# A change to a kernel

A Trainium2 kernel in raw Bass. Each change is traced through the code before it is run; then its result is given, and at the end why.

## The inputs

From the reference program:

~~~python
kernel_name = 'mk_xattn_ffn_d1_seqx_r8_f8f17d'
~~~

The reference program's inputs, by name, type and shape:

~~~text
x: float32 [2, 256, 256]
ctx_512: float32 [2, 512, 64]
L0_xattn_Wq: float32 [2048, 256]
L0_xattn_w_kc_q: float32 [16, 128, 192]
L0_xattn_w_kc_kv: float32 [16, 128, 64]
L0_xattn_W_qr: float32 [16, 192, 64]
L0_xattn_W_kr: float32 [16, 64, 64]
L0_xattn_Wo: float32 [256, 2048]
L0_ffn_gate_weight: float32 [32, 256]
L0_ffn_e_score_correction_bias: float32 [32]
L0_ffn_w1: float32 [32, 128, 256]
L0_ffn_w3: float32 [32, 128, 256]
L0_ffn_w2: float32 [32, 256, 128]
L0_ffn_ws1: float32 [128, 256]
L0_ffn_ws3: float32 [128, 256]
L0_ffn_ws2: float32 [256, 128]
~~~

## The kernel

This version passes the check below. Parts that the changes do not touch are left out, as marked.

~~~python
from contextlib import ExitStack
import numpy as np
import concourse.bass as bass
from concourse import mybir
ALU = mybir.AluOpType
ACT = mybir.ActivationFunctionType
AX = mybir.AxisListType
F32 = mybir.dt.float32
F32R = mybir.dt.float32r
U32 = mybir.dt.uint32
P = 128
B, S, D = 2, 256, 256
L, DC = 512, 64
H, K, R, CQ = 16, 128, 64, 192
T = B * S
TT = T // P
ND = D // P
LC = L // P
HALF = CQ // 2
E, G, GE, TOPG, TOPK, I = 32, 4, 8, 2, 4, 128
# ... lines 21 to 23 left out
NG = H // HG
NPG = HG // 2
NP = H // 2
NQT = 3
TAIL = 2 * HALF - P
WM = HG * (D + CQ)
WG = NPG * NQT * P + NPG * P
WN = HG * (DC + D)
WGRP = WM + WG + WN
ORDER_0 = ("M0", "M1", "A0", "B0", "C0", "G0", "M2", "M3", "R2", "A1", "B1", "C1", "G1", "P2", "N0", "N1")
ORDER = ("M0", "M1", "A0", "B0", "G0", "C0", "M2", "M3", "A1", "B1", "R2", "C1", "G1", "P2", "N0", "N1")
USES = len(ORDER)
TILES = H * B * (S // P)
TPG = TILES // NG
WE = 2 * ND * I + D
# ... lines 39 to 44 stand in the diff
    P + 3 * E + BLK + NK, P + 4 * E + BLK + NK
C_OV, C_END = C_END, C_END + E
# ... lines 47 to 53 stand in the diff
        def sem(name):
            return stack.enter_context(nc.semaphore(name))
        x_sb = sb("x_sb", [P, TT, D])
        xn = sb("xn", [P, TT, D])
        xnT = sb("xnT", [P, 2, ND, T], F32R)
        nmat = sb("nmat", [P, NP, D])
        rope = sb("rope", [P, NQT, 2, S])
        rtmp = sb("rtmp", [P, 6, T])
# ... lines 62 to 64 left out
        pT = sb("pT", [P, 2, 2, LC, S], F32R)
        ctmp = sb("ctmp", [P, 2, S])
        ctT = sb("ctT", [P, NP, T])
# ... lines 68 to 70 left out
        ident = sb("ident", [P, P])
        iota = sb("iota", [P, E])
# ... lines 73 to 96 left out
        pick = sb("pick", [P, NK])
        picki = sb("picki", [P, NK], U32)
        pickr = sb("pickr", [P, 2, NK], U32)
        vals = sb("vals", [P, NK])
        topw = sb("topw", [P, 2, TT, TOPK])
        over = sb("over", [P, 3, E])
        found = sb("found", [P, E])
        idx = sb("idx", [P, 2, NU], U32)
        eo = sb("eo", [P, E], U32)
# ... lines 106 to 111 stand in the diff
        def sb_early(name, shape, dt=F32):
            return early.enter_context(nc.sbuf_tensor(name, shape, dt))
        wring = sb_early("wring", [P, 2 * WGRP])
        msplit = sb_early("msplit", [P, SPL_M * 2 * WE], F32R)
        abuf = sb_early("abuf", [P, 2, NQT + 1, T])
        roped = sb_early("roped", [P, NPG, NQT, T])
        qsp = sb_early("qsp", [P, 4, 2, T], F32R)
# ... lines 119 to 121 left out
        bank = [stack.enter_context(nc.psum_tensor(f"bank{i}", [P, 512], F32)) for i in range(8)]
        work = bank[0:2]
        s_ps = bank[2:5]
        t_ps = bank[5:7]
        pv_ps = bank[7]
        r_ps = bank[3:5]
        o_ps = bank[0:2]
        lgT_ps = bank[7][:, 0:P]
        g_ps = bank[6][:, 0:P]
        sh_ps = bank[0:2]
        sy_ps = (bank[2], bank[5])
        rank_ps = bank[6][:, 0:TT * E]
        base_ps = bank[3][:, 0:E]
        incl_ps = bank[3][0:E, E:2 * E]
# ... lines 136 to 144 stand in the diff
        def wq(g, i, dc):
            a = half_of(g) + i * (D + CQ) + dc * P
            return wring[:, a:a + P]
        def wkcq(g, i):
            a = half_of(g) + i * (D + CQ) + D
# ... lines 150 to 164 left out
        rt_flat = rtmp[:, :, :].rearrange("p a t -> p (a t)")
        w_shared = rt_flat[:, 0:WE]
        xT_f = kvr[:, :, :, :].rearrange("p n a c -> p (n a c)").rearrange("p (d t) -> p d t", d=ND)
        lgT = masked[:, :, :].rearrange("p t e -> p (t e)")
        eq_v = prob[:, 0, :]
        sh_s, sh_g = prob[:, 1, :], prob[:, 2, :]
        ct_flat = ctT[:, :, :].rearrange("p n t -> p (n t)")
        one_st, one_ov = ct_flat[:, 0:T], ct_flat[:, T:2 * T]
        one_r = ct_flat[:, 2 * T:4 * T].rearrange("p (i r) -> p i r", r=BLK)
        sel_a, sel_b, em_a = ct_flat[:, 4 * T:5 * T], ct_flat[:, 5 * T:6 * T], ct_flat[:, 6 * T:6 * T + T // 2]
        xg = rope[:, :, :, :].rearrange("p k a s -> p (k a) s")
        xTu = nmat[:, 0:XS, :].rearrange("p r (d q) -> p r d q", d=ND)
        yu = nmat[:, XS:XS + YS, :]
        kv_flat = kv[:, :, :].rearrange("p n c -> p (n c)")
# ... lines 179 to 184 stand in the diff
        pad_row, val_row = moe[:, C_PAD:C_VAL], moe[:, C_VAL:C_TS]
        tri_s, tri_i = moe[0:E, C_TS:C_TI], moe[0:E, C_TI:C_OV]
        probs = [prob[:, 0, :], prob[:, 1, :], prob[:, 2, :], xn[:, 0:2, :].rearrange("p t d -> p (t d)")]
        def pv_of(hb):
            bk = s_ps[1 + hb % 2] if hb >= TILES // 2 - 2 else pv_ps
            return bk[:, (hb % 2) * S:(hb % 2 + 1) * S]
        def f(ap):
            return ap.bitcast(F32)
        d_x = sem("d_x"); d_kv = sem("d_kv"); d_const = sem("d_const"); d_rope = sem("d_rope"); d_gate = sem("d_gate")
        d_wm = [[sem(f"d_wm{i}_{j}") for j in range(HG)] for i in range(2)]
        d_wg = [sem(f"d_wg{i}") for i in range(2)]
        d_wn = [sem(f"d_wn{i}") for i in range(2)]
# ... lines 197 to 203 stand in the diff
        ln_std = sem("ln_std"); ln_mv = sem("ln_mv"); ln_xn = sem("ln_xn")
        kv_roped = sem("kv_roped"); kv_split = sem("kv_split")
        xT_mm = sem("xT_mm"); xT_hi = sem("xT_hi"); xT_lo = sem("xT_lo")
        kT_mm = sem("kT_mm"); kT_hi = sem("kT_hi"); kT_lo = sem("kT_lo")
        wk_full = sem("wk_full"); wk_out = sem("wk_out"); m_lo = sem("m_lo")
        rope_a = sem("rope_a"); rope_p = sem("rope_p")
        q_lo = sem("q_lo")
        s_mm = sem("s_mm"); s_max = sem("s_max"); s_exp = sem("s_exp"); s_inv = sem("s_inv"); s_norm = sem("s_norm")
        t_mm = sem("t_mm"); t_hi = sem("t_hi"); t_lo = sem("t_lo")
        pv_mm = sem("pv_mm"); c_half = sem("c_half"); c_sum = sem("c_sum")
        o_mm = sem("o_mm"); x1_done = sem("x1_done"); x1_stat = sem("x1_stat"); x2_std = sem("x2_std"); x2_mv = sem("x2_mv"); x2_n = sem("x2_n")
        y_mm = sem("y_mm"); y_fa = sem("y_fa"); y_fv = sem("y_fv")
        lgT_mm = sem("lgT_mm"); lgT_ev = sem("lgT_ev"); lg_mm = sem("lg_mm"); lg_sc = sem("lg_sc")
        sh1_mm = sem("sh1_mm"); sh3_mm = sem("sh3_mm"); sh_silu = sem("sh_silu"); sh_gated = sem("sh_gated")
        sh_mm = sem("sh_mm"); sh_sum = sem("sh_sum")
        em_done = sem("em_done"); cnt_mm = sem("cnt_mm"); rank_mm = sem("rank_mm"); ov_done = sem("ov_done")
        base_mm = sem("base_mm"); cmp_done = sem("cmp_done"); eo_mm = sem("eo_mm"); eo_done = sem("eo_done")
        st_done = sem("st_done"); ov_one = sem("ov_one"); r_done = sem("r_done")
        inv_mm = sem("inv_mm"); idx_done = sem("idx_done")
# ... lines 223 to 228 stand in the diff
            {0: "-N0", 1: "-N1", 2: "M0 M1", 4: "A0 B0", 6: "G0 C0 M2", 7: "M3", 9: "A1 B1", 10: "R0 R1", 11: "R2 C1", 12: "G1", 14: "P0", 15: "P1 P2"},
            {0: "-N0", 1: "-N1", 2: "M0 M1", 4: "A0 B0", 6: "G0 C0 M2", 7: "M3", 9: "A1 B1", 10: "R0 R1", 11: "R2 C1", 12: "G1", 14: "P0", 15: "P1 P2"},
            {0: "-N0", 1: "-N1", 3: "O0 O1", 5: "O2 O3", 8: "O4", 10: "O5", 12: "O6", 14: "S0"},
        ]
        def steps(t):
# ... lines 234 to 270 left out
        def _(sp):
            sp.dma_start(x_sb[:, :, :], x).then_inc(d_x, 16)
            def load_group(g, part):
# ... lines 274 to 277 left out
                sp.dma_start(wring[:, half_of(g) + a:half_of(g) + a + n], w_attn[g, :, a:a + n]).then_inc(s, 16)
            load_group(0, "m0")
            sp.dma_start(ident[:, :], ident_in).then_inc(d_const, 16)
            for i in range(1, HG):
                load_group(0, f"m{i}")
            sp.dma_start(kv[:, :, :], ctx_kv).then_inc(d_kv, 16)
            sp.dma_start(kvtab[:, :, :, :], rope_kv).then_inc(d_kv, 16)
            sp.dma_start(rope[:, :, :, :], rope_q).then_inc(d_rope, 16)
# ... lines 286 to 289 left out
            sp.dma_start(gateT[:, :, :], w_gate).then_inc(d_gate, 16)
            sp.dma_start(bias[:, :], gate_bias).then_inc(d_gate, 16)
            sp.dma_start(iota[:, :], iota_in).then_inc(d_gate, 16)
            sp.wait_ge(kv_roped, 1)
            sp.dma_start(moe[:, 0:C_END], moe_c).then_inc(d_moe, 16)
            for g in range(2, NG):
                sp.wait_ge(wk_full, N_DONE[g - 2])
                for part in ("m0", "m1", "m2", "m3", "g", "n"):
                    load_group(g, part)
            def load_expert(e):
                sp.dma_start(wall[:, e * WE:(e + 1) * WE], w_exp[e]).then_inc(d_ws, 16)
            held = 0
            for n, end in enumerate((WGRP, 2 * WGRP, 2 * WGRP + SPL_M * 2 * WE, 2 * WGRP + SPL_M * 2 * WE + 2 * (NQT + 1) * T)):
                if n == 0:
                    sp.wait_ge(wk_full, N_DONE[NG - 2])
                elif n == 1:
                    sp.wait_ge(wk_full, N_DONE[NG - 1])
                elif n == 2:
                    sp.wait_ge(wk_full, max(Q_DONE[NG - 1], N_DONE[NG - 1]))
                else:
                    sp.wait_ge(rope_p, ROPE_V + NQT * (NP - ROPE_V))
                while (held + 1) * WE <= end:
                    load_expert(held)
                    held += 1
            sp.wait_ge(q_lo, NP)
            sp.dma_start(w_shared, w_sh).then_inc(d_sh, 16)
            while (held + 1) * WE <= 2 * WGRP + SPL_M * 2 * WE + 2 * (NQT + 1) * T + NPG * NQT * T:
# ... lines 317 to 329 stand in the diff
                sp.wait_ge(fin, tt + 1)
                sp.dma_start(out[tt * P:(tt + 1) * P, :], x_sb[:, tt, :]).then_inc(d_out, 16)
            sp.wait_ge(d_out, 16 * TT)
        @block.tensor
        def _(pe):
            def split3(out_ap, a_hi, a_lo, b_hi, b_lo, first, last):
                pe.matmul(out_ap, a_hi, b_hi, start=first, stop=False)
                pe.matmul(out_ap, a_hi, b_lo, start=False, stop=False)
                return pe.matmul(out_ap, a_lo, b_hi, start=False, stop=last)
# ... lines 339 to 348 left out
            def step(g, kind, i):
# ... lines 350 to 352 left out
                if kind == "M":
                    pe.wait_ge(d_wm[g % 2][i], 16 * (g // 2 + 1))
                    for dc in range(ND):
                        mm = pe.matmul(work[u % 2][:, dc * CQ:(dc + 1) * CQ], wq(g, i, dc), wkcq(g, i),
                                       start=True, stop=True)
                    mm.then_inc(wk_full, 1)
                elif kind == "G":
                    pe.wait_ge(d_wg[g % 2], 16 * (g // 2 + 1))
                    for k in range(NQT):
                        mm = pe.matmul(work[u % 2][:, k * P:(k + 1) * P], wqrT(g, i, k), wkrT(g, i), start=True, stop=True)
                    mm.then_inc(wk_full, 1)
                elif kind == "N":
                    pe.wait_ge(d_wn[g % 2], 16 * (g // 2 + 1))
                    for k in range(2):
                        mm = pe.matmul(work[u % 2][k * DC:(k + 1) * DC, 0:D], wkv(g, 2 * i + k), woT(g, 2 * i + k),
                                       start=True, stop=True)
                    mm.then_inc(wk_full, 1)
                elif kind in "ABC":
                    k = "ABC".index(kind)
                    pe.wait_ge(m_lo, HG * g + 2 * i + 2)
                    if g == 0:
                        pe.wait_ge(xT_lo, ND)
                    for dc in range(ND):
                        mm = split3(work[u % 2][:, :], m_v[:, 0, dc, i, k, :], m_v[:, 1, dc, i, k, :],
                                    xnT[:, 0, dc, :], xnT[:, 1, dc, :], dc == 0, dc == ND - 1)
                    mm.then_inc(wk_full, 1)
                elif kind in "RP":
# ... lines 380 to 385 left out
                    mm = pe.matmul(work[u % 2][:, :], gmat[:, j, i, :], roped[:, j, i, :],
                                   start=(i == 0), stop=(i == NQT - 1))
                    if i == NQT - 1:
                        mm.then_inc(wk_full, 1)
                elif kind == "X":
                    pe.wait_ge(d_const, 16)
                    for tt in range(TT):
                        pe.wait_ge(ln_xn, tt + 1)
                        for dc in range(ND):
                            mm = pe.transpose(t_ps[dc][:, tt * P:(tt + 1) * P], xn[:, tt, dc * P:(dc + 1) * P], ident[:, :])
                    mm.then_inc(xT_mm, 1)
                elif kind == "K":
                    pe.wait_ge(kv_roped, 1)
                    for n in range(B * LC):
                        mm = pe.transpose(s_ps[n // LC][:, (n % LC) * P:(n % LC + 1) * P],
                                          kvr[:, n, :, :].rearrange("p a c -> p (a c)"), ident[:, :])
                    mm.then_inc(kT_mm, 1)
                elif kind == "O":
# ... lines 404 to 406 left out
                    for tt in range(TT):
                        mm = pe.matmul(o_ps[tt // 2][:, (tt % 2) * D:(tt % 2 + 1) * D], ctT[:, i, tt * P:(tt + 1) * P],
                                       nmat[:, i, :], start=(i == 0 and tt % 2 == 0), stop=(i == NP - 1 and tt % 2 == 1),
                                       skip_group_check=True)
                        if i == NP - 1 and tt % 2 == 1:
                            mm.then_inc(o_mm, 1)
# ... lines 413 to 427 left out
            def transposes(t):
# ... lines 429 to 431 left out
                for lc in range(LC):
                    mm = pe.transpose(t_ps[t % 2][:, lc * P:(lc + 1) * P], probs[t % 4][:, lc * P:(lc + 1) * P],
                                      ident[:, :])
                mm.then_inc(t_mm, 1)
            def attend(hb):
# ... lines 437 to 444 left out
                for n in range(2 * LC):
                    lc, hl = n // 2, n % 2
                    mm = pe.matmul(pv_of(hb), kvs[:, b * LC + lc, :], pT[:, hl, hb % 2, lc, :],
                                   start=(n == 0), stop=(n == 2 * LC - 1))
                mm.then_inc(pv_mm, 1)
# ... lines 450 to 464 left out
            def rows_T(k):
                pe.wait_ge(x2_n, 2 * k + 2)
                for tt in range(2 * k, 2 * k + 2):
                    for dc in range(ND):
                        mm = pe.transpose(r_ps[k][:, (dc * 2 + tt % 2) * P:(dc * 2 + tt % 2 + 1) * P],
                                          xn[:, tt, dc * P:(dc + 1) * P], ident[:, :])
                mm.then_inc(y_mm, 1)
            def logits_T(k):
                for dc in range(ND):
                    for tt in range(2 * k, 2 * k + 2):
                        mm = pe.matmul(lgT_ps[tt * E:(tt + 1) * E, :], gateT[:, dc, :], xT_f[:, dc, tt * P:(tt + 1) * P],
                                       start=(dc == 0), stop=(dc == ND - 1))
# ... lines 477 to 486 stand in the diff
                if u >= 2:
                    pe.wait_ge(gu_done, u - 1)
                for dc in range(ND):
                    for s, w in enumerate((over_w[u], u * WE)):
                        mm = pe.matmul(hu_ps[u % 2][s * BLK:(s + 1) * BLK, 0:2 * I], xTu[:, u % XS, dc, s * BLK:(s + 1) * BLK],
                                       wall[:, bass.ds(w + dc * 2 * I, 2 * I)], start=(dc == 0), stop=(dc == ND - 1))
                        if dc == ND - 1:
# ... lines 494 to 502 stand in the diff
                    pe.wait_ge(sh_sum, TT)
                if u >= 2:
                    pe.wait_ge(yu_ev, u - 1)
# ... lines 506 to 511 stand in the diff
                    mm = pe.matmul(sh_ps[w][:, :], w_shared[:, a:a + I], xT_f[:, dc, :], start=(dc == 0), stop=(dc == ND - 1))
                mm.then_inc(signal, 1)
            for k in range(TT // 2):
                rows_T(k)
            pe.wait_ge(d_gate, 48)
            for k, landed in enumerate((y_fa, y_fv)):
# ... lines 518 to 520 left out
            pe.transpose(g_ps, lgT, ident[:, :]).then_inc(lg_mm, 1)
# ... lines 522 to 527 left out
            for tt in range(TT):
                mm = pe.matmul(cnt_ps, emask[:, tt, :], ones_e, start=(tt == 0), stop=(tt == TT - 1))
            mm.then_inc(cnt_mm, 1)
# ... lines 531 to 534 left out
            mm = pe.matmul(rank_ps, lower, emask[:, :, :].rearrange("p t e -> p (t e)"), start=False, stop=True,
                           skip_group_check=True)
            mm.then_inc(rank_mm, 1)
            pe.wait_ge(ov_done, 1)
            pe.matmul(base_ps, over[0:E, 2, 0:1].to_broadcast([E, P]), tri_s, start=True, stop=True).then_inc(base_mm, 1)
# ... lines 540 to 543 left out
            for tt in range(TT):
                mm = pe.matmul(sy_ps[tt // 2][:, (tt % 2) * D:(tt % 2 + 1) * D], sh_g[:, tt * P:(tt + 1) * P],
                               w_shared[:, 2 * ND * I:2 * ND * I + D], start=True, stop=True)
                if tt % 2 == 1:
                    mm.then_inc(sh_mm, 1)
            pe.wait_ge(eo_done, 1)
            over_w = []
            for u in range(0, NU, 8):
                _, regs = nc.values_load_multi_w_load_instructions(
                    eo[0:1, u:u + 8], [mybir.EngineType.PE], min_val=0, max_val=(E - 1) * WE,
                    skip_runtime_bounds_check_because="VectorE takes the minimum with the last expert just before")
                over_w.extend(regs)
            for k in range(NK):
                if k == 0:
                    pe.wait_ge(ov_one, 1)
                    pe.wait_ge(st_done, 1)
                if k % TOPK == 0:
                    pe.wait_ge(r_done, k // TOPK + 1)
                for s, one in enumerate((one_ov[:, k * E:(k + 1) * E], one_st[:, k * E:(k + 1) * E])):
                    mm = pe.matmul(inv_ps[s * BLK:(s + 1) * BLK, :], one_r[:, k, :], one, start=(k == 0), stop=(k == NK - 1))
# ... lines 564 to 580 stand in the diff
        def _(act):
            act.wait_ge(ln_mv, TT)
            act.activation(std[:, 0:TT, 0], mv[:, 0:TT, 1], ACT.Sqrt, bias=epsc[:, :]).then_inc(ln_std, 1)
            act.activation(warm[:, 0:1], epsc[:, :], ACT.Exp)
            def step(g, kind, i):
# ... lines 586 to 588 left out
                if kind == "M":
# ... lines 590 to 592 left out
                    for dst, _, src in parts[:-1]:
                        act.copy(dst, src)
                    act.copy(parts[-1][0], parts[-1][2]).then_inc(wk_out, 1)
                elif kind == "G":
                    if g >= 1:
                        act.wait_ge(wk_full, use(g - 1, "RP"[i], 2) + 1)
                    act.copy(gmat[:, i, :, :].rearrange("p k n -> p (k n)"), work[u % 2][:, 0:NQT * P]).then_inc(wk_out, 1)
                elif kind == "N":
                    act.copy(nmat[:, NPG * g + i, :], work[u % 2][:, 0:D]).then_inc(wk_out, 1)
                elif kind in "AB":
# ... lines 603 to 605 left out
                    act.copy(abuf[:, i, "AB".index(kind), :], work[u % 2][:, :]).then_inc(wk_out, 1)
                elif kind == "C":
# ... lines 608 to 611 left out
                    act.copy(abuf[TAIL:P, i, 3, :], work[u % 2][0:TAIL, :]).then_inc(wk_out, 1)
                elif kind in "RP" and i == NQT - 1:
# ... lines 614 to 619 left out
                    act.copy(qsp[R:P, p % 4, 1, :], work[u % 2][R:P, :]).then_inc(wk_out, 1)
                elif kind == "X":
                    act.wait_ge(xT_mm, 1)
                    for dc in range(ND):
                        act.copy(xnT[:, 0, dc, :], t_ps[dc][:, :]).then_inc(xT_hi, 1)
                elif kind == "K":
                    act.wait_ge(kT_mm, 1)
                    for n in range(2):
                        act.copy(kdup[:, 0, n * L:(n + 1) * L], s_ps[n][:, :]).then_inc(kT_hi, 1)
# ... lines 629 to 641 left out
            def ctx_half(hb):
# ... lines 643 to 647 left out
                act.copy(ctmp[dst:dst + DC, hb % 2, :], pv_of(hb)[src:src + DC, :]).then_inc(c_half, 1)
# ... lines 649 to 666 left out
            act.copy(xT_f[:, :, 0:2 * P], r_ps[0][:, :].rearrange("p (d q) -> p d q", d=ND)).then_inc(y_fa, 1)
            act.wait_ge(lgT_mm, TT // 2)
            act.copy(lgT, lgT_ps).then_inc(lgT_ev, 1)
            act.wait_ge(lg_mm, 1)
            act.activation(sc[:, :, :].rearrange("p t e -> p (t e)"), g_ps, ACT.Sigmoid).then_inc(lg_sc, 1)
            for k in range(TT // 2):
                act.wait_ge(x2_n, 2 * k + 2)
                act.copy(x_sb[:, 2 * k:2 * k + 2, :].rearrange("p t d -> p (t d)"), o_ps[k][:, :]).then_inc(x1_done, 1)
            act.wait_ge(sh1_mm, 1)
# ... lines 676 to 685 stand in the diff
                    act.wait_ge(gu_done, u - 1)
                act.activation(su[:, u % 2, :], hu_ps[u % 2][:, 0:I], ACT.Silu).then_inc(su_done, 1)
# ... lines 688 to 694 stand in the diff
        @block.vector
        def _(dve):
            links = [0]
            def link(ins):
                links[0] += 1
                ins.then_inc(chain_v, 1)
                dve.wait_ge(chain_v, links[0])
            def norm_rows(o, got, signal):
                dve.wait_ge(got, 1)
                link(dve.reciprocal(rstd[:, o:o + TT, 0], std[:, o:o + TT, 0]))
                for tt in range(TT):
                    dve.tensor_scalar(xn[:, tt, :], x_sb[:, tt, :], mv[:, o + tt, 0:1], rstd[:, o + tt, :],
                                      ALU.subtract, ALU.mult).then_inc(signal, 1)
# ... lines 708 to 710 left out
            for tt in range(TT):
                last = dve.bn_stats(stat[:, tt, :], x_sb[:, tt, :])
# ... lines 713 to 716 left out
            def step(g, kind, i):
                if kind == "M":
                    u = use(g, kind, i)
                    dve.wait_ge(wk_out, u + 1)
                    for n, (hi, lo, src) in enumerate(m_parts(u, i)):
                        last = dve.tensor_tensor(lo, src, f(hi), ALU.subtract)
                    last.then_inc(m_lo, 1)
# ... lines 724 to 735 left out
                elif kind == "X":
                    for dc in range(ND):
                        dve.wait_ge(xT_hi, dc + 1)
                        dve.tensor_tensor(xnT[:, 1, dc, :], t_ps[dc][:, :], f(xnT[:, 0, dc, :]), ALU.subtract) \
                           .then_inc(xT_lo, 1)
                elif kind == "K":
                    for n in range(2):
                        dve.wait_ge(kT_hi, n + 1)
                        dve.tensor_tensor(kdup[:, 1, n * L:(n + 1) * L], s_ps[n][:, :], f(kdup[:, 0, n * L:(n + 1) * L]),
                                          ALU.subtract).then_inc(kT_lo, 1)
# ... lines 746 to 757 left out
            def normalise(t):
                dve.wait_ge(s_inv, t + 1)
                dve.tensor_scalar(probs[t % 4], probs[t % 4], rsum[:, t:t + 1], None, ALU.mult).then_inc(s_norm, 1)
            def prob_lo(t):
                hb, q = t // 2, slice((t % 2) * P, (t % 2 + 1) * P)
                dve.wait_ge(t_hi, t + 1)
                dve.tensor_tensor(pT[:, 1, hb % 2, :, q], t_ps[t % 2][:, :].rearrange("p (c q) -> p c q", c=LC),
                                  f(pT[:, 0, hb % 2, :, q]), ALU.subtract).then_inc(t_lo, 1)
            def ctx_sum(hb):
# ... lines 767 to 769 left out
                dve.tensor_tensor(ctT[r:r + DC, h // 2, b * S:(b + 1) * S], pv_of(hb)[r:r + DC, :],
                                  ctmp[r:r + DC, hb % 2, :], ALU.add).then_inc(c_sum, 1)
# ... lines 772 to 805 left out
            for tt in range(TT):
                dve.tensor_scalar(xn[:, tt, :], x1(tt), mv[:, TT + tt, 0:1], rstd[:, TT + tt, :],
                                  ALU.subtract, ALU.mult).then_inc(x2_n, 1)
            dve.wait_ge(y_mm, TT // 2)
            dve.tensor_copy(xT_f[:, :, 2 * P:T], r_ps[1][:, :].rearrange("p (d q) -> p d q", d=ND)).then_inc(y_fv, 1)
            def route():
                dve.wait_ge(lg_sc, 1)
                link(dve.tensor_tensor(sfc[:, :, :], sc[:, :, :], bias[:, :].unsqueeze(1).to_broadcast([P, TT, E]), ALU.add))
                for tt in range(TT):
                    for g in range(G):
                        last = dve.max(g8[:, tt, g, :], sfc[:, tt, g * GE:(g + 1) * GE])
                link(last)
                link(dve.tensor_tensor(gs[:, :, 0:G], g8[:, :, :, 0], g8[:, :, :, 1], ALU.add))
                for tt in range(TT):
                    last = dve.max(gtop[:, tt, :], gs[:, tt, :])
                link(last)
                for tt in range(TT):
                    last = dve.max_index(gidx[:, tt, :], gtop[:, tt, :], gs[:, tt, :])
# ... lines 824 to 834 left out
                for tt in range(TT):
                    last = dve.max(etop[:, tt, :], masked[:, tt, :])
                link(last)
                for tt in range(TT):
                    last = dve.max_index(eidx[:, tt, :], etop[:, tt, :], masked[:, tt, :])
# ... lines 840 to 846 left out
                dve.tensor_tensor(emask[:, :, :], two[:, :, 0, :], two[:, :, 1, :], ALU.add).then_inc(em_done, 1)
# ... lines 848 to 857 left out
            def slots():
# ... lines 859 to 861 left out
                dve.tensor_scalar(over[0:E, 2, :], over[0:E, 1, :], -8388608.0, 0.0, ALU.add, ALU.max).then_inc(ov_done, 1)
# ... lines 863 to 867 left out
                dve.tensor_tensor(found[0:E, :], iota[0:E, :], incl_ps, ALU.is_ge).then_inc(cmp_done, 1)
# ... lines 869 to 874 left out
                dve.tensor_scalar(eo[0:E, :], eo_ps, float(E - 1), float(WE), ALU.min, ALU.mult).then_inc(eo_done, 1)
# ... lines 876 to 880 left out
                dve.tensor_tensor(one_st.rearrange("p (i e) -> p i e", e=E), eq_v.rearrange("p (i e) -> p i e", e=E),
                                  vals[:, :].unsqueeze(2).to_broadcast([P, NK, E]), ALU.mult).then_inc(st_done, 1)
                one = one_ov.rearrange("p (i e) -> p i e", e=E)
                link(dve.tensor_tensor(one, iota_over.unsqueeze(1).to_broadcast([P, NK, E]),
                                       pickr[:, 1, :].unsqueeze(2).to_broadcast([P, NK, E]), ALU.is_equal))
                dve.tensor_tensor(one, one, val_row.unsqueeze(2).to_broadcast([P, NK, E]), ALU.mult).then_inc(ov_one, 1)
                for tt in range(TT):
                    ks = slice(tt * TOPK, (tt + 1) * TOPK)
                    dve.tensor_tensor(one_r[:, ks, :], iota_b.unsqueeze(1).to_broadcast([P, TOPK, BLK]),
                                      pickr[:, 0, ks].unsqueeze(2).to_broadcast([P, TOPK, BLK]), ALU.is_equal).then_inc(r_done, 1)
            def places():
                first = eidxf[:, :, 0:TOPK]
                flag, home, row = (placef[:, n, :].rearrange("p (t k) -> p t k", t=TT) for n in range(3))
                link(dve.tensor_scalar(placef[:, 0, :], pick[:, :], 4096.0, float(P), ALU.is_ge, ALU.mult))
                link(dve.scalar_tensor_tensor(home, first, 1.0, flag, ALU.add, ALU.mult))
                link(dve.scalar_tensor_tensor(home, flag, -0.5, home, ALU.mult, ALU.add))
# ... lines 897 to 903 stand in the diff
                link(dve.scalar_tensor_tensor(idx[:, 0, :], inv_ps, -1.0, found[:, :], ALU.add, ALU.add))
                dve.tensor_scalar(idx[:, 1, :], idx[:, 0, :], T - 1, None, ALU.bitwise_and).then_inc(idx_done, 1)
            def gated(u):
                dve.wait_ge(su_done, u + 1)
                if u >= 2:
# ... lines 909 to 918 stand in the diff
                    dve.wait_ge(d_yu[u % YS], 16 * (u // YS))
                dve.tensor_copy(yu[:, u % YS, :], yu_ps[u % 2][:, 0:D]).then_inc(yu_ev, 1)
            dve.wait_ge(d_gate, 48)
            dve.wait_ge(d_moe, 16)
            route()
            dve.wait_ge(sh3_mm, 1)
            dve.wait_ge(sh_silu, 1)
            dve.tensor_tensor(sh_g, sh_ps[1][:, :], sh_s, ALU.mult).then_inc(sh_gated, 1)
# ... lines 927 to 932 stand in the diff
                if tt % 2 == 0:
                    dve.wait_ge(sh_mm, tt // 2 + 1)
                dve.tensor_tensor(x_sb[:, tt, :], sy_ps[tt // 2][:, (tt % 2) * D:(tt % 2 + 1) * D], x_sb[:, tt, :],
                                  ALU.add).then_inc(sh_sum, 1)
# ... lines 937 to 958 stand in the diff
            def link(ins):
                links[0] += 1
                ins.then_inc(chain_p, 1)
                pool.wait_ge(chain_p, links[0])
            pool.wait_ge(d_kv, 32)
            hd = DC // 2
            for b in range(B):
                rows = slice(b * LC, (b + 1) * LC)
                pool.tensor_tensor(kvr[:, rows, 0, :], kv[:, rows, :], kvtab[:, :, 0, :], ALU.mult)
                pool.tensor_tensor(kvr[:, rows, 1, 0:hd], kv[:, rows, hd:DC], kvtab[:, :, 1, 0:hd], ALU.mult)
                link(pool.tensor_tensor(kvr[:, rows, 1, hd:DC], kv[:, rows, 0:hd], kvtab[:, :, 1, hd:DC], ALU.mult))
            link(pool.tensor_tensor(kvr[:, :, 0, :], kvr[:, :, 0, :], kvr[:, :, 1, :], ALU.add))
# ... lines 971 to 983 left out
            def gather(u):
                if u >= XG:
                    pool.wait_ge(xt_mm, u - XG + 1)
                pool.indirect_dma_start(xg[:, u % XG, :], None, xn_dram, bass.IndirectOffsetOnAxis(idx[:, 1, u:u + 1], 0)) \
                    .then_inc(d_xg[u % XG], 16)
# ... lines 989 to 995 stand in the diff
            for u in range(XG):
                gather(u)
            for u in range(XG, NU):
# ... lines 999 to 1005 stand in the diff
def rope_tables(length, dim):
    inv = (np.float32(1.0) / np.float32(10000.0) ** (np.arange(0, dim, 2, dtype=np.float32) / np.float32(dim)))
    f = np.arange(length, dtype=np.float32)[:, None] * inv.astype(np.float32)[None, :]
    return np.repeat(np.sin(f), 2, axis=-1), np.repeat(np.cos(f), 2, axis=-1)
def tile_rows():
# ... lines 1011 to 1013 left out
    return [np.array(t) for t in (ab[0], ab[1], c)]
def kernel(x, ctx_512, L0_xattn_Wq, L0_xattn_w_kc_q, L0_xattn_w_kc_kv, L0_xattn_W_qr, L0_xattn_W_kr, L0_xattn_Wo,
# ... lines 1016 to 1024 left out
    w_attn = np.zeros((NG, P, WGRP), f32)
# ... lines 1026 to 1049 left out
    w_exp = expert(a(L0_ffn_w1), a(L0_ffn_w3), a(L0_ffn_w2))
    w_sh = expert(a(L0_ffn_ws1)[None], a(L0_ffn_ws3)[None], a(L0_ffn_ws2)[None])[0]
    sin_q, cos_q = rope_tables(S, CQ)
    rope_q = np.zeros((P, NQT, 2, S), f32)
# ... lines 1054 to 1058 left out
    sign = np.where(np.arange(DC) < DC // 2, f32(-1), f32(1))
    rope_kv = c(np.stack([cos_k, sin_k * sign], 1).reshape(LC, P, 2, DC).transpose(1, 0, 2, 3).astype(f32))
    ident = np.eye(P, dtype=f32)
    iota = c(np.broadcast_to(np.arange(E, dtype=f32), (P, E)))
    moe_c = np.zeros((P, C_END), f32)
    moe_c[:, C_LT:C_ONE] = np.triu(np.ones((P, P), f32), 1)
    moe_c[:, C_ONE:C_IOTA] = 1.0
    moe_c[:, C_IOTA:C_PAD] = np.arange(BLK)
    row = np.arange(P)[:, None]
    moe_c[:, C_PAD:C_VAL] = TOPK * T + 1 + np.arange(NU) * P + row
    tk = np.arange(NK)
    moe_c[:, C_VAL:C_TS] = (tk % TOPK) * T + (tk // TOPK) * P + row + 1
    moe_c[0:E, C_TS:C_TI] = np.triu(np.ones((E, E), f32), 1)
    moe_c[0:E, C_TI:C_OV] = np.triu(np.ones((E, E), f32))
# ... lines 1073 to 1083 stand in the diff
    return r.results[0]["out_rows"].reshape(B, S, D)
~~~

## The check

Each version is built for the chip and then run in the instruction-level simulator with its race detector on. The run must end, and the outputs must be finite and agree with the reference within bounds. A version can fail by a data race, a semaphore race, a deadlock, NaN or inf, wrong values, a read of memory that it has not written, or a refusal by the build. The simulator fills memory that was never written with NaN and refuses most reads of bytes that still belong to an earlier tile.

## Change 1, to the kernel above

~~~diff
--- before.py
+++ after.py
@@ -39,6 +39,9 @@
 NX = E + 1
 BLK = 64
 NU = E
+DIR = 8
+NG_U = NU - DIR
+YD = 4
 XG, XS, YS, GS = 6, 4, 4, 4
 NK = TT * TOPK
 C_LT, C_ONE, C_IOTA, C_PAD, C_VAL, C_TS, C_TI, C_END = 0, P, P + E, P + E + BLK, P + 2 * E + BLK, P + 2 * E + BLK + NK, \
@@ -47,7 +50,7 @@
 SPL_M = 3
 ROPE_V = 1
 LOOK = 3
-def build(nc, x, ctx_kv, w_attn, w_gate, gate_bias, w_exp, rope_q, rope_kv, ident_in, iota_in, w_sh, moe_c, xn_dram, y_dram, out):
+def build(nc, x, ctx_kv, w_attn, w_gate, gate_bias, w_exp, rope_q, rope_kv, ident_in, iota_in, w_sh, moe_c, iota_t, xn_dram, y_dram, out):
     with ExitStack() as stack:
         def sb(name, shape, dt=F32):
             return stack.enter_context(nc.sbuf_tensor(name, shape, dt))
@@ -106,6 +109,8 @@
         place = sb("place", [P, 2, NK], U32)
         placef = sb("placef", [P, 3, NK])
         wsum = sb("wsum", [P, TT, 3])
+        wslot = sb("wslot", [P, DIR])
+        tokf = sb("tokf", [P, DIR])
         epsc = sb("epsc", [P, 1])
         warm = sb("warm", [P, 2])
         early = ExitStack()
@@ -136,9 +141,11 @@
         eo_ps = bank[4][0:E, 0:E]
         cnt_ps = bank[7][0:E, 0:E]
         inv_ps = bank[7][:, E:E + NU]
-        xt_ps = bank[3:5]
+        xt_ps = bank[3]
         hu_ps = bank[0:2]
-        gt_ps = bank[6:8]
+        gt_ps = bank[6]
+        acc_ps = (bank[4], bank[7])
+        sw_ps = bank[7][:, D:D + DIR]
         yu_ps = (bank[2], bank[5])
         def half_of(g):
             return (g % 2) * WGRP
@@ -179,6 +186,11 @@
         su = kv_flat[:, 0:2 * I].rearrange("p (r n) -> p r n", r=2)
         gu = kv_flat[:, 2 * I:4 * I].rearrange("p (r n) -> p r n", r=2)
         gTu = ctmp[:, :, :].rearrange("p a s -> p (a s)")[:, 0:GS * P].rearrange("p (r n) -> p r n", r=GS)
+        one_hot = pT[:, :, :, :, :].rearrange("p a b c s -> p (a b c s)")[:, 0:DIR * T].rearrange("p (u t) -> p u t", u=DIR)
+        yd = xnT[:, :, :, :].rearrange("p a d t -> p (a d t)")[:, 0:YD * 2 * D].rearrange("p (r a d) -> p r a d", r=YD, a=2)
+        tokens = rt_flat[:, 2 * T:3 * T]
+        w_st, w_ov = (ct_flat[:, 6 * T + n * NK * DIR:6 * T + (n + 1) * NK * DIR].rearrange("p (i e) -> p i e", e=DIR)
+                      for n in range(2))
         y4 = ctT[:, :, :].rearrange("p n t -> p (n t)").rearrange("p (t k d) -> p t k d", t=TT, k=TOPK)
         iota_over = moe[:, C_OV:C_END]
         lower, ones_e, iota_b = moe[:, C_LT:C_ONE], moe[:, C_ONE:C_IOTA], moe[:, C_IOTA:C_PAD]
@@ -197,7 +209,7 @@
         d_ws = sem("d_ws")
         d_sh = sem("d_sh"); d_moe = sem("d_moe"); d_xn = [sem(f"d_xn{i}") for i in range(TT)]
         d_xg = [sem(f"d_xg{i}") for i in range(XG)]; d_yu = [sem(f"d_yu{i}") for i in range(YS)]
-        d_y4 = [sem(f"d_y4{i}") for i in range(TT)]
+        d_y4 = [sem(f"d_y4{i}") for i in range(TT * TOPK)]
         d_out = sem("d_out")
         chain_v = sem("chain_v")
         chain_p = sem("chain_p")
@@ -223,6 +235,8 @@
         placed = sem("placed")
         xt_mm = sem("xt_mm"); xt_ev = sem("xt_ev"); hu_mm = sem("hu_mm"); su_done = sem("su_done"); gu_done = sem("gu_done")
         gt_mm = sem("gt_mm"); gt_ev = sem("gt_ev"); yu_mm = sem("yu_mm"); yu_ev = sem("yu_ev")
+        d_iota = sem("d_iota"); w_one = sem("w_one"); sw_mm = sem("sw_mm"); sw_done = sem("sw_done")
+        oh_done = sem("oh_done"); acc_mm = sem("acc_mm")
         fin = sem("fin")
         PLAN = [
             {1: "-C1 -G1", 2: "-P0", 3: "-P1 -P2", 4: "-N0 -N1 M0 M1", 5: "A0 B0 G0", 6: "C0", 7: "M2 M3", 8: "A1", 9: "B1", 10: "R0 R1", 11: "R2 C1", 12: "G1", 13: "P0", 14: "P1", 15: "P2"},
@@ -317,13 +331,14 @@
                 load_expert(held)
                 held += 1
             sp.wait_ge(s_mm, TILES)
+            sp.dma_start(tokens, iota_t).then_inc(d_iota, 16)
             while held < E:
                 load_expert(held)
                 held += 1
             for tt in range(TT):
                 sp.wait_ge(x2_n, tt + 1)
                 sp.dma_start(xn_dram[tt * P:(tt + 1) * P, :], xn[:, tt, :]).then_inc(d_xn[tt], 16)
-            for u in range(NU):
+            for u in range(NG_U):
                 sp.wait_ge(yu_ev, u + 1)
                 sp.dma_start(y_dram[u * P:(u + 1) * P, :], yu[:, u % YS, :]).then_inc(d_yu[u % YS], 16)
             for tt in range(TT):
@@ -477,10 +492,10 @@
                 mm.then_inc(lgT_mm, 1)
             def x_rows(u):
                 pe.wait_ge(d_xg[u % XG], 16 * (u // XG + 1))
-                if u >= 2:
-                    pe.wait_ge(xt_ev, u - 1)
+                if u >= 2 and u % 2 == 0:
+                    pe.wait_ge(xt_ev, u)
                 for dc in range(ND):
-                    mm = pe.transpose(xt_ps[u % 2][:, dc * P:(dc + 1) * P], xg[:, u % XG, dc * P:(dc + 1) * P], ident[:, :])
+                    mm = pe.transpose(xt_ps[:, (u % 2 * ND + dc) * P:(u % 2 * ND + dc + 1) * P], xg[:, u % XG, dc * P:(dc + 1) * P], ident[:, :])
                 mm.then_inc(xt_mm, 1)
             def hidden(u):
                 pe.wait_ge(xt_ev, u + 1)
@@ -494,9 +509,9 @@
                             mm.then_inc(hu_mm, 1)
             def g_rows(u):
                 pe.wait_ge(gu_done, u + 1)
-                if u >= 2:
-                    pe.wait_ge(gt_ev, u - 1)
-                pe.transpose(gt_ps[u % 2][:, 0:P], gu[:, u % 2, :], ident[:, :]).then_inc(gt_mm, 1)
+                if u >= 2 and u % 2 == 0:
+                    pe.wait_ge(gt_ev, u)
+                pe.transpose(gt_ps[:, (u % 2) * P:(u % 2 + 1) * P], gu[:, u % 2, :], ident[:, :]).then_inc(gt_mm, 1)
             def out_rows(u):
                 pe.wait_ge(gt_ev, u + 1)
                 if u == 0:
@@ -506,6 +521,22 @@
                 for s, w in enumerate((over_w[u], u * WE)):
                     pe.matmul(yu_ps[u % 2][s * BLK:(s + 1) * BLK, 0:D], gTu[:, u % GS, s * BLK:(s + 1) * BLK],
                               wall[:, bass.ds(w + 2 * ND * I, D)], start=True, stop=True).then_inc(yu_mm, 1)
+            def slot_weights():
+                pe.wait_ge(w_one, 2)
+                for k in range(NK):
+                    for s, one in enumerate((w_ov, w_st)):
+                        mm = pe.matmul(sw_ps[s * BLK:(s + 1) * BLK, :], one_r[:, k, :], one[:, k, :], start=(k == 0), stop=(k == NK - 1))
+                        if k == NK - 1:
+                            mm.then_inc(sw_mm, 1)
+            def combine(u):
+                pe.wait_ge(yu_ev, NG_U + u + 1)
+                pe.wait_ge(oh_done, u + 1)
+                for hl in range(2):
+                    for tt in range(TT):
+                        mm = pe.matmul(acc_ps[tt // 2][:, (tt % 2) * D:(tt % 2 + 1) * D], one_hot[:, u, tt * P:(tt + 1) * P],
+                                       yd[:, u % YD, hl, :], start=(u == 0 and hl == 0 and tt % 2 == 0),
+                                       stop=(u == DIR - 1 and hl == 1 and tt % 2 == 1), skip_group_check=True)
+                mm.then_inc(acc_mm, 1)
             def shared_hidden(w, signal):
                 for dc in range(ND):
                     a = dc * 2 * I + w * I
@@ -564,17 +595,22 @@
                     if k == NK - 1:
                         mm.then_inc(inv_mm, 1)
             pe.wait_ge(d_ws, 16 * E)
-            for j in range(NU // 2 + 2):
+            for j in range(NU // 2 + 3):
                 if j < NU // 2:
                     x_rows(2 * j)
                     x_rows(2 * j + 1)
-                if j >= 2:
+                if 2 <= j < NU // 2 + 2:
                     g_rows(2 * j - 4)
                     g_rows(2 * j - 3)
                 if 1 <= j <= NU // 2:
                     hidden(2 * j - 2)
                     hidden(2 * j - 1)
-                if j >= 2:
+                if j == 2:
+                    slot_weights()
+                if 2 * j - 6 >= NG_U:
+                    combine(2 * j - 6 - NG_U)
+                    combine(2 * j - 5 - NG_U)
+                if 2 <= j < NU // 2 + 2:
                     out_rows(2 * j - 4)
                     out_rows(2 * j - 3)
         @block.scalar
@@ -676,10 +712,10 @@
             act.activation(sh_s, sh_ps[0][:, :], ACT.Silu).then_inc(sh_silu, 1)
             act.wait_ge(sh3_mm, 1)
             def x_evict(u):
-                act.wait_ge(xt_mm, u + 1)
+                act.wait_ge(xt_mm, u + 2)
                 if u >= XS:
-                    act.wait_ge(hu_mm, 2 * (u - XS) + 2)
-                act.copy(xTu[:, u % XS, :, :], xt_ps[u % 2][:, 0:ND * P].rearrange("p (d q) -> p d q", d=ND)).then_inc(xt_ev, 1)
+                    act.wait_ge(hu_mm, 2 * (u + 1 - XS) + 2)
+                act.copy(xTu[:, u % XS:u % XS + 2, :, :].rearrange("p r d q -> p (r d q)"), xt_ps[:, :]).then_inc(xt_ev, 2)
             def silu(u):
                 act.wait_ge(hu_mm, 2 * u + 2)
                 if u >= 2:
@@ -688,7 +724,6 @@
             for j in range(NU // 2 + 1):
                 if j < NU // 2:
                     x_evict(2 * j)
-                    x_evict(2 * j + 1)
                 if j >= 1:
                     silu(2 * j - 2)
                     silu(2 * j - 1)
@@ -897,7 +932,36 @@
                 link(dve.tensor_scalar(placef[:, 2, :], pickr[:, 1, :], -float(BLK), float(P // BLK), ALU.add, ALU.mult))
                 link(dve.scalar_tensor_tensor(row, pick[:, :].rearrange("p (t k) -> p t k", t=TT), 4096.0, row, ALU.is_lt, ALU.mult))
                 link(dve.tensor_tensor(home, home, row, ALU.add))
-                dve.tensor_tensor(place[:, 1, :], placef[:, 1, :], pickr[:, 0, :], ALU.add).then_inc(placed, 1)
+                link(dve.tensor_tensor(placef[:, 1, :], placef[:, 1, :], pickr[:, 0, :], ALU.add))
+                link(dve.scalar_tensor_tensor(topw[:, 0, :, :].rearrange("p t k -> p (t k)"), placef[:, 1, :], float(NG_U * P),
+                                              topw[:, 1, :, :].rearrange("p t k -> p (t k)"), ALU.is_lt, ALU.mult))
+                dve.tensor_scalar(place[:, 1, :], placef[:, 1, :], float(NG_U * P - 1), None, ALU.min).then_inc(placed, 1)
+            def weight_ones():
+                tw = topw[:, 1, :, :].rearrange("p t k -> p (t k)")
+                link(dve.scalar_tensor_tensor(vals[:, :], pick[:, :], 4096.0, tw, ALU.is_ge, ALU.mult))
+                dve.tensor_tensor(w_st, eq_v.rearrange("p (i e) -> p i e", e=E)[:, :, NG_U:NU],
+                                  vals[:, :].unsqueeze(2).to_broadcast([P, NK, DIR]), ALU.mult).then_inc(w_one, 1)
+                link(dve.tensor_tensor(w_ov, iota_over[:, NG_U:NU].unsqueeze(1).to_broadcast([P, NK, DIR]),
+                                       pickr[:, 1, :].unsqueeze(2).to_broadcast([P, NK, DIR]), ALU.is_equal))
+                dve.tensor_tensor(w_ov, w_ov, tw.unsqueeze(2).to_broadcast([P, NK, DIR]), ALU.mult).then_inc(w_one, 1)
+                link(dve.tensor_copy(tokf[:, :], idx[:, 1, NG_U:NU]))
+            def hot_row(u):
+                if u == 0:
+                    dve.wait_ge(d_iota, 16)
+                dve.tensor_scalar(one_hot[:, u, :], tokens, tokf[:, u:u + 1], None, ALU.is_equal).then_inc(oh_done, 1)
+            def weighted_rows(u):
+                dve.wait_ge(yu_mm, 2 * (NG_U + u) + 2)
+                if u >= YD:
+                    dve.wait_ge(acc_mm, u - YD + 1)
+                y, w = yu_ps[u % 2][:, 0:D], wslot[:, u:u + 1]
+                link(dve.tensor_scalar(yd[:, u % YD, 0, :], y, w, None, ALU.mult))
+                dve.scalar_tensor_tensor(yd[:, u % YD, 1, :], y, w, yd[:, u % YD, 0, :].bitcast(F32), ALU.mult, ALU.subtract) \
+                   .then_inc(yu_ev, 1)
+            def add_rows(tt):
+                for k in range(TOPK):
+                    dve.wait_ge(d_y4[tt * TOPK + k], 16)
+                    link(dve.scalar_tensor_tensor(x_sb[:, tt, :], y4[:, tt, k, :], topw[:, 0, tt, k:k + 1], x_sb[:, tt, :],
+                                                  ALU.mult, ALU.add))
             def tables():
                 dve.wait_ge(inv_mm, 2)
                 link(dve.scalar_tensor_tensor(found[:, :], inv_ps, 0.0, pad_row, ALU.is_equal, ALU.mult))
@@ -909,10 +973,10 @@
                     dve.wait_ge(gt_mm, u - 1)
                 dve.tensor_tensor(gu[:, u % 2, :], hu_ps[u % 2][:, I:2 * I], su[:, u % 2, :], ALU.mult).then_inc(gu_done, 1)
             def gT_evict(u):
-                dve.wait_ge(gt_mm, u + 1)
+                dve.wait_ge(gt_mm, u + 2)
                 if u >= GS:
-                    dve.wait_ge(yu_mm, 2 * (u - GS) + 2)
-                dve.tensor_copy(gTu[:, u % GS, :], gt_ps[u % 2][:, 0:P]).then_inc(gt_ev, 1)
+                    dve.wait_ge(yu_mm, 2 * (u + 1 - GS) + 2)
+                dve.tensor_copy(gTu[:, u % GS:u % GS + 2, :].rearrange("p r n -> p (r n)"), gt_ps[:, 0:2 * P]).then_inc(gt_ev, 2)
             def y_evict(u):
                 dve.wait_ge(yu_mm, 2 * u + 2)
                 if u >= YS:
@@ -927,6 +991,7 @@
             slots()
             tables()
             top_weights()
+            weight_ones()
             dve.wait_ge(x1_done, TT // 2)
             places()
             for tt in range(TT):
@@ -937,22 +1002,30 @@
             for j in range(1, NU // 2 + 2):
                 if j >= 2:
                     gT_evict(2 * j - 4)
-                    gT_evict(2 * j - 3)
                 if j <= NU // 2:
                     gated(2 * j - 2)
                     gated(2 * j - 1)
-                if j >= 2:
-                    y_evict(2 * j - 4)
-                    y_evict(2 * j - 3)
+                if j == 3:
+                    dve.wait_ge(sw_mm, 2)
+                    dve.tensor_copy(wslot[:, :], sw_ps).then_inc(sw_done, 1)
+                    dve.wait_ge(sw_done, 1)
+                if 0 <= j - 4 < DIR:
+                    hot_row(j - 4)
+                for u in (2 * j - 4, 2 * j - 3):
+                    if 0 <= u < NG_U:
+                        y_evict(u)
+                    elif u >= NG_U:
+                        weighted_rows(u - NG_U)
+                if j == NU // 2:
+                    add_rows(0)
             dve.wait_ge(sh_sum, TT)
-            for tt in range(TT):
-                dve.wait_ge(d_y4[tt], 16 * TOPK)
-                for k in range(TOPK):
-                    last = dve.scalar_tensor_tensor(x_sb[:, tt, :], y4[:, tt, k, :], topw[:, 1, tt, k:k + 1], x_sb[:, tt, :],
-                                                    ALU.mult, ALU.add)
-                    if k < TOPK - 1:
-                        link(last)
-                last.then_inc(fin, 1)
+            for tt in range(1, TT):
+                add_rows(tt)
+                if tt == 1:
+                    dve.wait_ge(acc_mm, DIR)
+                for k in ((0, 1) if tt == 1 else (tt,)):
+                    dve.tensor_tensor(x_sb[:, k, :], acc_ps[k // 2][:, (k % 2) * D:(k % 2 + 1) * D], x_sb[:, k, :],
+                                      ALU.add).then_inc(fin, 1)
         @block.gpsimd
         def _(pool):
             links = [0]
@@ -989,7 +1062,7 @@
             def collect(tt, k):
                 i = tt * TOPK + k
                 pool.indirect_dma_start(y4[:, tt, k, :], None, y_dram, bass.IndirectOffsetOnAxis(place[:, 1, i:i + 1], 0)) \
-                    .then_inc(d_y4[tt], 16)
+                    .then_inc(d_y4[i], 16)
             for tt in range(TT):
                 pool.wait_ge(d_xn[tt], 16)
             pool.wait_ge(idx_done, 1)
@@ -999,7 +1072,7 @@
                 gather(u)
             pool.wait_ge(placed, 1)
             for r in range(YS):
-                pool.wait_ge(d_yu[r], 16 * (NU // YS))
+                pool.wait_ge(d_yu[r], 16 * (NG_U // YS))
             for tt in range(TT):
                 for k in range(TOPK):
                     collect(tt, k)
@@ -1073,11 +1146,12 @@
     moe_c[:, C_OV:C_END] = BLK * (1 + np.arange(E))
     nc = bacc.Bacc("TRN2", target_bir_lowering=False, num_devices=1)
     arrays = {"x": x_l, "ctx_kv": kv_l, "w_attn": w_attn, "w_gate": gate_l, "gate_bias": bias_l, "w_exp": c(w_exp),
-              "rope_q": rope_q, "rope_kv": rope_kv, "ident": ident, "iota": iota, "w_sh": c(w_sh), "moe_c": moe_c}
+              "rope_q": rope_q, "rope_kv": rope_kv, "ident": ident, "iota": iota, "w_sh": c(w_sh), "moe_c": moe_c,
+              "iota_t": c(np.broadcast_to(np.arange(T, dtype=f32), (P, T)))}
     aps = [nc.dram_tensor(f"in_{n}", v.shape, mybir.dt.from_np(v.dtype), kind="ExternalInput").ap()
            for n, v in arrays.items()]
     xn_dram = nc.dram_tensor("xn_rows", (T, D), F32, kind="Internal").ap()
-    y_dram = nc.dram_tensor("y_rows", (NU * P, D), F32, kind="Internal").ap()
+    y_dram = nc.dram_tensor("y_rows", (NG_U * P, D), F32, kind="Internal").ap()
     out = nc.dram_tensor("out_rows", (T, D), F32, kind="ExternalOutput").ap()
     build(nc, *aps, xn_dram, y_dram, out)
     r = run_bass_kernel_spmd(nc, [{f"in_{n}": v for n, v in arrays.items()}], core_ids=[0])
~~~

### Trace

1. Hunks in order.
 - Constants DIR=8, NG_U=24, YD=4; new `iota_t` argument.
 - New SBUF tiles `wslot` and `tokf`, [128,8] each.
 - PSUM: `xt_ps` becomes bank 3 alone, `gt_ps` bank 6 alone; new `acc_ps` (banks 4 and 7) and `sw_ps` (bank 7, columns 256:264).
 - Views: `one_hot` over `pT`, `yd` over `xnT`, `tokens` over `rtmp`, `w_st`/`w_ov` over `ctT`.
 - Semaphores: `d_y4` goes from 4 to 16; six new ones.
 - SP: `tokens` load; stores only for u<24.
 - PE: paired `x_rows`/`g_rows`, `slot_weights`, `combine`, loop to 19 trips.
 - ACT: paired `x_evict`.
 - DVE: `places` masks weights, `weight_ones`, `hot_row`, `weighted_rows`, `add_rows`, paired `gT_evict`, new tail.
 - Pool: `d_y4[i]`, wait of 16*(24//4).
 - Host: `iota_t`, and `y_rows` of 3072 rows.

2. View sizes. `pT` holds 2*2*4*256=4096 elements and `one_hot` needs 8*512=4096. `xnT` holds 2*2*512=2048 and `yd` needs 4*2*256=2048. Both are F32R, so `combine` has F32R on both operands. `tokens` is columns 1024:1536 of `rtmp` (3072 columns); WE=2*2*128+256=768, so `w_shared` at 0:768 is disjoint. `w_st` and `w_ov` are 16*8=128 columns each, at 3072:3328 of `ctT` (4096). `one_r` is 1024:2048. No overlap among the live ones. The SBUF tiles grow by 64 bytes per partition. About 150 named semaphores fit the 256 on the core that the Trainium skill's overview gives, of which some are reserved.

3. Does the `tokens` load hit live rope data? SP issues it after `sp.wait_ge(q_lo, NP)` and `sp.wait_ge(s_mm, TILES)`; every split query comes from matmuls over `roped`, which come after the rope products. The reader waits `d_iota` 16 in `hot_row(0)`. Other possible views of those columns are in lines left out. The argument order of `arrays` puts `iota_t` after `moe_c`, as the signature does.

4. Paired x path. `x_rows(0)` and `(1)` fill columns 0:256 and 256:512 of bank 3; `x_evict(0)` waits `xt_mm` 2, copies 512 columns to slots 0 and 1, and raises `xt_ev` by 2. `x_rows(2)` waits `xt_ev` 2, so bank 3 is never written under the ACT read; the odd partner needs no extra wait because the eviction waits for both. `x_evict(4)` reuses slots 0 and 1 and waits `hu_mm` 2*1+2=4, hidden(0) and (1). Last, `x_evict(30)` waits 2*27+2=56, hidden(27). `hidden(u)` waits u+1, met by the pair's count. Earlier DVE reads of `base_ps`/`incl_ps` in bank 3 precede `idx_done`, which precedes the gathers that `x_rows` waits for.

5. Paired g path. `g_rows(2)` waits `gt_ev` 2; `gT_evict(0)` waits `gt_mm` 2. `gT_evict(4)` waits `yu_mm` 2*1+2=4, out_rows(0) and (1), before slots 0 and 1 are replaced. `gated(2)` waits `gt_mm` 1, unchanged.

6. Can the queues close a cycle? PE trip j needs, from DVE, `gated(2j-4)` and `(2j-3)` and `gT_evict(2j-6)`, all in DVE trip j-1 before its y section. At trip 16, PE needs `xt_ev` nothing (x_rows ended at 15), gated(28), and `combine(2)`,`(3)` need `yu_ev` 28, units 26 and 27, DVE trip 15. DVE trip 16 runs `weighted_rows(4)` and `(5)`, which need `acc_mm` 1 and then 2, from PE trip 15. Trip 17 needs 3 and 4, from PE trip 16. PE trip 18 runs `combine(6)` and `(7)` after units 30 and 31. No cycle there.

7. `add_rows(0)` sits in DVE trip 16. It waits `d_y4[0..3]`; Pool collects after `d_yu` reaches 96 on each slot, six stores, units 0 to 23, evicted by DVE trip 13. Gathers end with gather(31) waiting `xt_mm` 26. The wait is satisfiable without anything DVE does later.

8. Do the collects overwrite `w_st` while PE reads? `y4[:,3,0,:]` covers 3072:3328 exactly. Pool issues only after `d_yu`, which follows `yu_ev`, then `yu_mm` of out_rows, issued on PE after `slot_weights` at j=2. The Trainium skill's TensorE page says matmuls complete in program order, so those reads are over.

9. Bank 7. `slot_weights` waits `w_one` 2, raised by DVE after the linked `inv_ps` read in `tables`. DVE reads `sw_ps` after `sw_mm` 2; the next PE write to bank 7 is `combine(0)` at j=15, which waits `yu_ev` 25, raised after that copy. The halves 0:64 and 64:128 are different quadrants, so two open groups do not clear each other under the skill's PSUM rule.

10. Accumulation in `acc_ps`. For u=0, hl=0, tt=0 starts bank 4 and tt=1 finds cleared bits and overwrites; tt=2 and 3 likewise in bank 7. All later matmuls add. `acc_mm` 8 precedes the DVE reads. Bank 4's old user `eo_ps` was read before `eo_done`, on which PE waited.

11. Values. Row half s=0 is overflow (`w_ov`) and s=1 the expert's own (`w_st`), matching `enumerate((one_ov, one_st))`-type order in `inv_ps`: rows 64 upward for own, as `home` adds 64. Are padding slots harmful? Their weight is 0 since no pick selects them, and `idx & 511` is a legal token. A pick in units 24..31 gets `topw[:,0]`=0 and place capped at 3071, a row unit 23 writes, so 0 times finite data. `yd` splits y*w into rounded high part and remainder; the 0/1 `one_hot` keeps it near fp32.

12. DVE read-after-write. `placef[:,1]` and masked `topw[:,0]` are linked; `vals`, `w_ov` and `tokf` are linked; `wslot` waits `sw_done`; `yd` high part is linked before the subtract. `weight_ones` reads `topw[:,1]` right behind `top_weights`, whose closing lines are left out; whether its last instruction is linked cannot be told. `idx[:,1]` has linked instructions between it and the `tokf` copy.

13. Tail. `fin` rises for rows 0 and 1 after `add_rows(1)`, then 2, then 3, the order SP counts. Row 0's `add_rows(0)` ended with a linked add in trip 16. SP's waits of 1 to 4 match.

14. Weighing: no printed line yields a cycle, bank conflict or wrong index. The riskiest new access is `w_st` beneath `y4`, closed by `pool.wait_ge(d_yu[r], 16 * (NG_U // YS))`. The remaining doubt is the unseen end of `top_weights` and unseen aliases. The forecast is a pass.

Verdict before the run: it passes the check (chance of passing: 80 in 100).

### Result

The version passed the check. It also gave the right result on a Trainium2 chip.

## Why change 1 passed

A near version failed with a data race:

~~~text
PsumBankConflict: PSUM bank conflict (core 0): PE WRITE(bank3) and the earlier Activation READ(bank3) both use PSUM bank 3, partitions 0-31, and nothing orders them: the earlier instruction is Activation instruction #271 and engine PE is only synchronized with Activation instructions through #270.
Prior Instruction I-3659 : ACT TensorCopy wait:S[xt_mm]>=1 out=[dt.float32@nmat_set:[[2048, 128], [1, 256]]] in=[dt.float32@bank3_set:[[512, 128], [1, 256]]]  update:S[xt_ev]++1
[cut]
~~~

From that version to this one (the hunks that bear on the fault; 3 others are left out):

~~~diff
--- before.py
+++ after.py
@@ -142,7 +142,7 @@
         cnt_ps = bank[7][0:E, 0:E]
         inv_ps = bank[7][:, E:E + NU]
-        xt_ps = [bank[3][:, n * D:(n + 1) * D] for n in range(2)]
+        xt_ps = bank[3]
         hu_ps = bank[0:2]
-        gt_ps = [bank[6][:, n * P:(n + 1) * P] for n in range(2)]
+        gt_ps = bank[6]
         acc_ps = (bank[4], bank[7])
         sw_ps = bank[7][:, D:D + DIR]
@@ -493,8 +493,8 @@
             def x_rows(u):
                 pe.wait_ge(d_xg[u % XG], 16 * (u // XG + 1))
-                if u >= 2:
-                    pe.wait_ge(xt_ev, u - 1)
+                if u >= 2 and u % 2 == 0:
+                    pe.wait_ge(xt_ev, u)
                 for dc in range(ND):
-                    mm = pe.transpose(xt_ps[u % 2][:, dc * P:(dc + 1) * P], xg[:, u % XG, dc * P:(dc + 1) * P], ident[:, :])
+                    mm = pe.transpose(xt_ps[:, (u % 2 * ND + dc) * P:(u % 2 * ND + dc + 1) * P], xg[:, u % XG, dc * P:(dc + 1) * P], ident[:, :])
                 mm.then_inc(xt_mm, 1)
             def hidden(u):
@@ -713,8 +713,8 @@
             act.wait_ge(sh3_mm, 1)
             def x_evict(u):
-                act.wait_ge(xt_mm, u + 1)
+                act.wait_ge(xt_mm, u + 2)
                 if u >= XS:
-                    act.wait_ge(hu_mm, 2 * (u - XS) + 2)
-                act.copy(xTu[:, u % XS, :, :], xt_ps[u % 2][:, 0:ND * P].rearrange("p (d q) -> p d q", d=ND)).then_inc(xt_ev, 1)
+                    act.wait_ge(hu_mm, 2 * (u + 1 - XS) + 2)
+                act.copy(xTu[:, u % XS:u % XS + 2, :, :].rearrange("p r d q -> p (r d q)"), xt_ps[:, :]).then_inc(xt_ev, 2)
             def silu(u):
                 act.wait_ge(hu_mm, 2 * u + 2)
@@ -725,5 +725,4 @@
                 if j < NU // 2:
                     x_evict(2 * j)
-                    x_evict(2 * j + 1)
                 if j >= 1:
                     silu(2 * j - 2)
~~~

The easiest break is bank 3, which now holds the transposes of two units. PE's `x_rows(1)` fills columns 256:512 with no `xt_ev` wait, so ACT must not read columns 0:256 meanwhile. The line that holds it is `act.wait_ge(xt_mm, u + 2)`: one copy of `xt_ps[:, :]` starts only after both units are written. In the other direction, `if u >= 2 and u % 2 == 0:` with `pe.wait_ge(xt_ev, u)` keeps the next pair behind that copy; the odd unit follows it in PE order.

The near version had the same shared bank, but evicted per unit after `act.wait_ge(xt_mm, u + 1)`, and PE waited `xt_ev` only to u - 1. Its message shows an ACT copy of 256 columns waiting `xt_mm` >= 1, so `x_evict(0)`, against an unordered PE write to bank 3. The write is likely `x_rows(1)`: `x_rows(2)` waits `xt_ev` 1, which that copy raises. Different columns do not help.

The rule is in the message and in the skill's PSUM page: accesses by two engines to one bank and quadrant need an order, whatever the address. The page says a collision on the chip raises an error and can corrupt data; the near version on a chip is not run.

The trace in hindsight. The forecast was right. Step 4 decided it: `x_evict(0)` waits for both transposes and `x_rows(2)` waits for that copy.

False steps:
- Step 2, "About 150 named semaphores": the printed declarations make 130.
- Step 6, "PE needs `xt_ev` nothing" at trip 16: `hidden(30)` and `hidden(31)` wait for 31 and 32, met by `x_evict(30)`.
- Step 6, "all in DVE trip j-1 before its y section", is true of the three it lists, but as a list of PE's needs it is incomplete: `out_rows(2j-4)` also waits `gt_ev` 2j-3, from `gT_evict(2j-4)` in DVE trip j. No cycle follows.

"No overlap among the live ones" (step 2) leaned on left-out lines: `em_a` covers 3072:3328, exactly `w_st` and `w_ov`. The pass settles that, the end of `top_weights` (step 12) and the unseen `rtmp` aliases (step 3).

To carry over. When two units' PSUM outputs are packed into one bank and evicted by one copy, check that the reader waits for every write of the group and that the next group's first write waits for that read; disjoint columns do not separate two engines.
